# A change to a kernel

A Trainium2 kernel in raw Bass. Each change is traced through the code before it is run; then its result is given, and at the end why.

## The inputs

From the reference program:

~~~python
kernel_name = 'mk_gps_d1_gnn_r8_7035f7'
~~~

The reference program's inputs, by name, type and shape:

~~~text
x: float32 [6250, 256]
src: int32 [100000]
dst: int32 [100000]
edge_type_8: int32 [100000]
L0_gnn_bases: float32 [2, 30, 256, 256]
L0_gnn_coeffs: float32 [2, 8, 30]
L0_gnn_self_loops: float32 [2, 256, 256]
L0_mix_wq: float32 [256, 256]
L0_mix_bq: float32 [256]
L0_mix_wk: float32 [256, 256]
L0_mix_bk: float32 [256]
L0_mix_wv: float32 [256, 256]
L0_mix_bv: float32 [256]
L0_mix_wo: float32 [256, 256]
L0_mix_bo: float32 [256]
L0_ffn_router_w: float32 [32, 256]
L0_ffn_router_b: float32 [32]
L0_ffn_W1: float32 [32, 256, 64]
L0_ffn_b1: float32 [32, 64]
L0_ffn_W2: float32 [32, 64, 256]
L0_ffn_b2: float32 [32, 256]
~~~

## The kernel

This version passes the check below. Parts that the changes do not touch are left out, as marked.

~~~python
from contextlib import ExitStack
import numpy as np
import concourse.bass as bass
from concourse import mybir
F32 = mybir.dt.float32
F32R = mybir.dt.float32r
BF16 = mybir.dt.bfloat16
I32 = mybir.dt.int32
ALU = mybir.AluOpType
ACT = mybir.ActivationFunctionType
AX = mybir.AxisListType
ds = bass.ds
P = 128
N, D = 6250, 256
NB = -(-N // P)
NP = NB * P
LAST = N - (NB - 1) * P
H2 = D // P
# ... lines 19 to 21 left out
NBASE = 30
RW = R + 1
TPG = 4
NG = -(-NT // TPG)
# ... lines 26 to 38 stand in the diff
class Scope:
    def __init__(self, nc, ctx, tag):
        self.nc, self.ctx, self.tag = nc, ctx, tag
    def sb(self, name, shape, dt=F32):
        return self.ctx.enter_context(self.nc.sbuf_tensor(f"{self.tag}_{name}", shape, dt))
    def ps(self, name, shape, dt=F32):
        return self.ctx.enter_context(self.nc.psum_tensor(f"{self.tag}_{name}", shape, dt))
    def sem(self, name):
        return self.nc.alloc_semaphore(f"{self.tag}_{name}")
# ... lines 48 to 52 left out
class Shared:
    def __init__(self, nc, ctx):
        s = Scope(nc, ctx, "g")
        self.xT = s.sb("xT", [P, H2, NP])
# ... lines 57 to 60 left out
        self.iota = s.sb("iota", [P, P])
        self.ident = s.sb("ident", [P, P])
# ... lines 63 to 65 left out
        self.e_in, self.bi_out, self.bound_in, self.scattered = (s.sem(n) for n in ("e_in", "bi_out", "bound_in", "scattered"))
        self.landed = [[s.sem(f"landed{l}_{j}") for j in range(RG)] for l in range(2)]
        self.landed_back = [s.sem(f"landed_back{j}") for j in range(RG)]
        self.dve_own = s.sem("dve_own")
        self.xT_ps, self.xT_ok = s.sem("xT_ps"), s.sem("xT_ok")
        self.moved = [s.sem(f"moved{k}") for k in range(2)]
        self.agg_sems = {n: s.sem(n) for n in ("slot_ok", "groups_in", "gate", "ring_ok", "agg_ok", "agg_free",
                                               *(f"oh_ok{t}" for t in range(TPG)), *(f"oh_free{t}" for t in range(TPG)))}
        dram = lambda name, shape, dt: nc.dram_tensor(name, shape, dt).ap()
        self.table = [dram(f"table{l}", (NP * RW, D), F32) for l in range(2)]
# ... lines 76 to 83 stand in the diff
    IC = 8
    NS = D // 4 // IC
    HALVES = [slice(0, IC * D // 2), slice(IC * D // 2, IC * D)]
    with ExitStack() as ctx:
        s = Scope(nc, ctx, "pre")
# ... lines 89 to 91 left out
        st = s.sb("st", [P, 4, G])
# ... lines 93 to 96 left out
        before = s.sb("before", [P, NG - 1])
# ... lines 98 to 109 left out
        pT = s.ps("pT", [P, G, H2 * P])
        pw = s.ps("pw", [4 * R, IC * D])
        x_in, x_pad, io, const_ok = (s.sem(n) for n in ("x_in", "x_pad", "io", "const_ok"))
        e_in, bi_out, bound_in = g.e_in, g.bi_out, g.bound_in
        dve_own = g.dve_own
        var_ok, std_ok, xn_ok, xn_free = (s.sem(n) for n in ("var_ok", "std_ok", "xn_ok", "xn_free"))
        xT_ps, xT_psfree = s.sem("xT_ps"), s.sem("xT_psfree")
        bi_ok = s.sem("bi_ok")
        cf_zero, cf_in, bs_free, w_ps, w_psfree = (s.sem(n) for n in ("cf_zero", "cf_in", "bs_free", "w_ps", "w_psfree"))
        w_sb, w_out = s.sem("w_sb"), g.moved
        bs_in = [s.sem(f"bs_in{k}") for k in range(2)]
        bases = [a["L0_gnn_bases"][l].rearrange("b (q i) o -> q b (i o)", q=4) for l in range(2)]
        block = ctx.enter_context(nc.Block())
# ... lines 123 to 146 left out
            def load(l, c, k):
                take(eng, bs_free)
                for q in range(4):
                    eng.dma_start(bs[q * NBASE:(q + 1) * NBASE, k, :],
                                  bases[l][q, :, ds(c * (IC * D), IC * D)]).then_inc(bs_in[k], 16)
# ... lines 152 to 172 left out
            def seq(ins):
                ins.then_inc(dve_own, 1)
                take(eng, dve_own)
# ... lines 176 to 210 left out
        def _(eng):
            def weights(l, c, k):
                take(eng, bs_in[k], 64)
                for half in HALVES:
                    take(eng, w_psfree)
                    for n in range(half.start, half.stop, 512):
                        mm = nc.tensor.matmul(pw[:, n:n + 512], cf[:, l, :], bs[:, k, n:n + 512], start=True, stop=True)
                    mm.then_inc(w_ps, 1)
            def norm(c):
                take(eng, xn_ok)
                take(eng, xT_psfree)
                for j in range(G):
                    for h in range(H2):
                        mm = nc.tensor.transpose(pT[:, j, h * P:(h + 1) * P], xn[:, j, h * P:(h + 1) * P], g.ident[:, :])
                mm.then_inc(xT_ps, 1)
            eng.wait_ge(const_ok, 1)
            eng.wait_ge(cf_in, 128)
            steps(eng, weights, norm)
        @block.scalar
        def _(eng):
            def weights(l, c, k):
                take(eng, w_out[k], 64)
                for half in HALVES:
                    take(eng, w_ps)
                    nc.scalar.copy(wst[:, k, half], pw[:, half]).then_inc(w_sb, 1)
# ... lines 236 to 242 left out
            def norm(c):
                take(eng, var_ok)
                nc.scalar.activation(st[:, 3, :], st[:, 2, :], ACT.Sqrt).then_inc(std_ok, 1)
                take(eng, xT_ps)
                eng.sem_inc(xn_free, 1)
                for j in range(G):
                    ins = nc.scalar.copy(g.xT[:, :, ds(c * (G * P) + j * P, P)],
                                         pT[:, j, :].rearrange("p (h n) -> p h n", h=H2))
                ins.then_inc(xT_psfree, 1)
# ... lines 252 to 258 left out
def attention(nc, g, a):
    with ExitStack() as ctx:
# ... lines 261 to 270 left out
        kf = s.sb("kf", [P, 2, D])
        vb = s.sb("vb", [P, 2, H2, P + 2])
        mask = s.sb("mask", [P, P])
        kvd = s.sb("kvd", [P, H2, P])
# ... lines 275 to 281 stand in the diff
        p_ok, p_free, kt_ok, er_ok, kf_ok, kf_free = (s.sem(n) for n in ("p_ok", "p_free", "kt_ok", "er_ok", "kf_ok", "kf_free"))
        kv_done = s.sem("kv_done")
        row = lambda name: a[name].rearrange("(o d) -> o d", o=1).to_broadcast([P, D])
        mat = lambda name: a[name].rearrange("(h p) d -> p h d", p=P)
        with ExitStack() as c1:
            s1 = Scope(nc, c1, "att1")
# ... lines 288 to 291 left out
            def _(eng):
                eng.dma_start(wkv[:, :, 0:D], mat("L0_mix_wk")).then_inc(load, 16)
                eng.dma_start(wkv[:, :, D:2 * D], mat("L0_mix_wv")).then_inc(load, 16)
                eng.dma_start(bkv[:, 0:D], row("L0_mix_bk")).then_inc(load, 16)
                eng.dma_start(bkv[:, D:2 * D], row("L0_mix_bv")).then_inc(load, 16)
                eng.dma_start(wq[:, :, :], mat("L0_mix_wq")).then_inc(load, 16)
# ... lines 298 to 313 stand in the diff
                eng.sem_inc(cut_free, 2)
                with eng.Fori(0, NB // 2) as i:
                    copy(i * 2, 0)
                    copy(i * 2 + 1, 1)
                copy(NB - 1, 0)
            @block.tensor
            def _(eng):
                def project(b, k):
                    take(eng, p_free)
                    take(eng, cut_ok)
                    for h in range(H2):
                        mm = nc.tensor.matmul(pk[:, k, :], cut[:, k, h, :], wkv[:, h, :],
                                              start=(h == 0), stop=(h == H2 - 1))
                    mm.then_inc(p_ok, 1)
                def outer(k, first=False, last=False):
                    rows = LAST if last else P
                    take(eng, kf_ok)
                    for h in range(H2):
                        mm = nc.tensor.matmul(pkv[:, h, 0:P + 2], kf[0:rows, k, h * P:(h + 1) * P], vb[0:rows, k, h, :],
                                              start=first, stop=last, skip_group_check=True)
                    mm.then_inc(kv_done if last else kf_free, 1)
                eng.wait_ge(load, 128)
# ... lines 336 to 346 left out
            def _(eng):
                def seq(ins):
                    ins.then_inc(dve_own, 1)
                    take(eng, dve_own)
                def front(k):
# ... lines 352 to 354 left out
                    nc.vector.tensor_tensor(kt[:, k, :], pk[:, k, 0:D], bkv[:, 0:D], ALU.add).then_inc(kt_ok, 1)
                    nc.vector.tensor_tensor(vb[:, k, :, 0:P], pk[:, k, D:2 * D].rearrange("p (h n) -> p h n", h=H2),
                                            bkv[:, D:2 * D].rearrange("p (h n) -> p h n", h=H2), ALU.add).then_inc(p_free, 1)
                def back(k):
                    take(eng, er_ok)
                    nc.vector.scalar_tensor_tensor(out=kf[:, k, :], in0=ke[:, k, :], scalar=1.0, in1=kr[:, k, :],
                                                   op0=ALU.min, op1=ALU.add).then_inc(kf_ok, 1)
# ... lines 362 to 380 left out
            def _(eng):
                def block_k(k):
                    take(eng, kt_ok)
                    nc.scalar.activation(ke[:, k, :], kt[:, k, :], ACT.Exp)
                    nc.scalar.activation(kr[:, k, :], kt[:, k, :], ACT.Relu).then_inc(er_ok, 1)
                with eng.Fori(0, NB // 2):
                    block_k(0)
                    block_k(1)
                block_k(0)
        with ExitStack() as c2:
            queries_and_messages(nc, g, a, c2, wq, wo, bq, bo, kvd, ksd)
CHUNKS = [(n, min(n + 512, RW * D)) for n in range(0, RW * D, 512)]
# ... lines 393 to 400 left out
    def __init__(self, nc, s, g, l):
        self.nc, self.g, self.l = nc, g, l
        self.wr = s.sb("wr", [P, H2, RW, D])
        self.rows = s.sb("rows", [P, 2, RW * D])
        self.pm = s.ps("pm", [P, len(CHUNKS), 512])
        self.chunk_ok, self.chunk_free, self.rows_ok = s.sem("chunk_ok"), s.sem("chunk_free"), s.sem("rows_ok")
        self.stored = [s.sem(f"stored{k}") for k in range(2)]
    def multiply(self, eng, xT, first=0, end=len(CHUNKS)):
# ... lines 409 to 416 left out
    def multiply_split(self, eng, x, w, first=0, end=len(CHUNKS)):
# ... lines 418 to 425 left out
    def store(self, eng, b, k):
        take(eng, self.stored[k], 16)
        for n, (lo, hi) in enumerate(CHUNKS):
            take(eng, self.chunk_ok)
            ins = self.nc.scalar.copy(self.rows[:, k, lo:hi], self.pm[:, n, 0:hi - lo])
            ins.then_inc(self.chunk_free if hi < RW * D else self.rows_ok, 1)
        take(eng, self.rows_ok)
        eng.sem_inc(self.chunk_free, 1)
        eng.dma_start(table_rows(self.g, self.l, b), self.rows[:, k, :]).then_inc(self.stored[k], 16)
# ... lines 435 to 461 left out
    xb = s.sb("xb", [P, 2, D])
    ob = s.sb("ob", [P, 2, D])
# ... lines 464 to 466 left out
    dve_own = g.dve_own
    load, cut_ok, cut_free = s.sem("load"), s.sem("cut_ok"), s.sem("cut_free")
    high_ok, low_ok = s.sem("high_ok"), s.sem("low_ok")
    q_ok, q_free, qe_ok, qf_ok, nd_ok, oT_ok = (s.sem(n) for n in ("q_ok", "q_free", "qe_ok", "qf_ok", "nd_ok", "oT_ok"))
    o_ok, o_free, ob_ok, xb_free = (s.sem(n) for n in ("o_ok", "o_free", "ob_ok", "xb_free"))
    xb_in = [s.sem(f"xb_in{k}") for k in range(2)]
    ob_out = [s.sem(f"ob_out{k}") for k in range(2)]
    block = ctx.enter_context(nc.Block())
# ... lines 475 to 477 left out
        def load_x(b, k, rows=P):
            take(eng, xb_free)
            eng.dma_start(xb[0:rows, k, :], a["x"][ds(b * P, rows), :]).then_inc(xb_in[k], 16)
        def store(b, k):
            take(eng, ob_ok)
            eng.dma_start(g.base[ds(b * P, P), :], ob[:, k, :]).then_inc(ob_out[k], 16)
# ... lines 484 to 497 left out
    def _(eng):
        def step(b, k, prev):
            take(eng, cut_free)
            nc.gpsimd.tensor_copy(cut[:, k, :, :], g.xT[:, :, ds(b * P, P)]).then_inc(cut_ok, 1)
        eng.sem_inc(cut_free, 2)
        blocks_in_twos(eng, step)
# ... lines 504 to 554 left out
        def seq(ins):
            ins.then_inc(dve_own, 1)
            take(eng, dve_own)
# ... lines 558 to 604 left out
        self.oh = s.sb("oh", [P, TPG, P])
# ... lines 606 to 609 left out
        self.landed = g.landed[l]
        self.agg_ok, self.agg_free = sems["agg_ok"], sems["agg_free"]
        self.oh_ok = [sems[f"oh_ok{t}"] for t in range(TPG)]
# ... lines 613 to 694 left out
def gnn_first(nc, g, a):
    with ExitStack() as ctx:
# ... lines 697 to 701 left out
        xT = s.sb("xT", [P, H2, P])
        dm = s.sb("dm", [P, 1])
        pT = s.ps("pT", [P, 512])
        load, xn_ok, xn_free = (s.sem(n) for n in ("load", "xn_ok", "xn_free"))
        dve_own, xT_ps, xT_ok, own_in = g.dve_own, g.xT_ps, g.xT_ok, g.moved
        block = ctx.enter_context(nc.Block())
        @block.sync
        def _(eng):
            load_weights(eng, g, a, m.wr, 1, load)
            agg.count(eng)
        @block.gpsimd
        def _(eng):
            agg.gather(eng)
        @block.vector
        def _(eng):
            def seq(ins):
                ins.then_inc(dve_own, 1)
                take(eng, dve_own)
# ... lines 720 to 737 left out
        def _(eng):
            def step(b, k, prev):
# ... lines 740 to 744 left out
                for h in range(H2):
                    mm = nc.tensor.transpose(pT[:, h * P:(h + 1) * P], xn[:, h * P:(h + 1) * P], g.ident[:, :])
                mm.then_inc(xT_ps, 1)
            take(eng, agg.ring_ok)
            eng.wait_ge(load, 48)
# ... lines 750 to 754 left out
        def _(eng):
            def step(b, k, prev):
                rows = g.table[0][ds(b * (P * RW), P * RW), :].rearrange("(p r) d -> p r d", r=RW)
                eng.dma_start(own[:, k, :], rows[:, R, :]).then_inc(own_in[k], 16)
# ... lines 759 to 762 left out
                nc.scalar.copy(xT[:, :, :], pT[:, 0:D].rearrange("p (h n) -> p h n", h=H2)).then_inc(xT_ok, 1)
# ... lines 764 to 767 left out
def gnn_second(nc, g, a, r):
    with ExitStack() as ctx:
# ... lines 770 to 772 left out
        base = s.sb("base", [P, 2, D])
        sm = s.sb("sm", [P, D])
        xf = s.sb("xf", [P, 2, D])
        xfT = s.sb("xfT", [P, H2, P])
# ... lines 777 to 796 stand in the diff
            def seq(ins):
# ... lines 798 to 804 stand in the diff
                                                   in1=own[:, k, :], op0=ALU.mult, op1=ALU.add))
                eng.sem_inc(agg.agg_free, 1)
                take(eng, base_in[k], 16)
                seq(nc.vector.tensor_tensor(x2, sm[:, :], base[:, k, :], ALU.add))
# ... lines 809 to 827 stand in the diff
            def logits(k):
                take(eng, xf_ok)
                for h in range(H2):
                    mm = nc.tensor.transpose(pT[:, h * P:(h + 1) * P], xf[:, k, h * P:(h + 1) * P], g.ident[:, :])
                mm.then_inc(xT_ps, 1)
                take(eng, xfT_ok)
# ... lines 834 to 1156 stand in the diff
    padded = np.full((NTP * P,), fill, edges.dtype)
    padded[:NE] = edges
    return np.ascontiguousarray(padded.reshape(NTP, P).T)
def kernel(**inputs):
    import concourse.bacc as bacc
    from concourse.bass_utils import run_bass_kernel_spmd
    layout = dict(inputs)
    layout["src"] = by_partition(np.asarray(inputs["src"]), 0)
    layout["dst"] = by_partition(np.asarray(inputs["dst"]), PAD_DST)
    layout["edge_type_8"] = by_partition(np.asarray(inputs["edge_type_8"]), 0)
# ... lines 1167 to 1173 stand in the diff
        value = np.ascontiguousarray(value)
        arrays[f"in_{name}"] = value
        a[name] = nc.dram_tensor(f"in_{name}", value.shape, mybir.dt.from_np(value.dtype), kind="ExternalInput").ap()
    out = nc.dram_tensor("out", (N, D), F32, kind="ExternalOutput").ap()
    program(nc, a, out)
    result = run_bass_kernel_spmd(nc, [arrays], core_ids=[0])
    return result.results[0]["out"]
~~~

## The check

Each version is built for the chip and then run in the instruction-level simulator with its race detector on. The run must end, and the outputs must be finite and agree with the reference within bounds. A version can fail by a data race, a semaphore race, a deadlock, NaN or inf, wrong values, a read of memory that it has not written, or a refusal by the build. The simulator fills memory that was never written with NaN and refuses most reads of bytes that still belong to an earlier tile.

## Change 1, to the kernel above

~~~diff
--- before.py
+++ after.py
@@ -26,13 +26,14 @@
 NTP = NG * TPG
 RG = 8
 ROW = D + 4
+SKIP = 1 << 20
+XS = 8
 HD = 32
 E, HID = 32, 64
 MAXT = (NP + E * (P - 1)) // P
-TU = 4
 EPS = 1e-5
 PAD_DST = 8 * N
-assert MAXT % TU == 0
+assert MAXT % XS == 0
 def take(eng, sem, n=1):
     eng.wait_ge(sem, n)
     eng.sem_inc(sem, -n)
@@ -76,8 +77,7 @@
         self.wrel = dram("wrel", (2 * R, D * D), F32)
         self.bounds = dram("bounds", (P,), I32)
         self.base = dram("base", (NP, D), F32)
-        self.bucket = dram("bucket", ((MAXT + TU) * P, D), F32)
-        self.routed = dram("routed", (MAXT * P, D), F32)
+        self.bucket = dram("bucket", (MAXT * P, ROW), F32)
 def prepare(nc, g, a):
     G = 7
     NL = NB // G
@@ -275,7 +275,7 @@
         ksum = s.sb("ksum", [P, H2])
         ksd = s.sb("ksd", [P, H2, P])
         cut = s.sb("cut", [P, 2, H2, P])
-        zrow = s.sb("zrow", [P, D])
+        zrow = s.sb("zrow", [P, ROW])
         zrow_ok, zeroed = s.sem("zrow_ok"), s.sem("zeroed")
         cut_ok, cut_free = s.sem("cut_ok"), s.sem("cut_free")
         load, dve_own = s.sem("load"), g.dve_own
@@ -298,16 +298,16 @@
                 eng.dma_start(wo[:, :, :], mat("L0_mix_wo")).then_inc(load, 16)
                 eng.dma_start(bo[:, :], row("L0_mix_bo")).then_inc(load, 16)
                 eng.dma_start(bq[:, :], a["L0_mix_bq"]).then_inc(load, 16)
-                eng.wait_ge(zrow_ok, 1)
+                eng.wait_ge(zrow_ok, 2)
                 eng.dma_start(g.bucket.rearrange("(t p) d -> p t d", p=P),
-                              zrow[:, :].unsqueeze(1).to_broadcast([P, MAXT + TU, D])).then_inc(zeroed, 16)
-                eng.dma_start(g.routed[NB * P:MAXT * P, :].rearrange("(t p) d -> p t d", p=P),
-                              zrow[:, :].unsqueeze(1).to_broadcast([P, MAXT - NB, D])).then_inc(zeroed, 16)
-                eng.wait_ge(zeroed, 32)
+                              zrow[:, :].unsqueeze(1).to_broadcast([P, MAXT, ROW])).then_inc(zeroed, 16)
+                eng.wait_ge(zeroed, 16)
                 eng.wait_ge(load, 128)
             @block.gpsimd
             def _(eng):
                 nc.gpsimd.memset(zrow[:, :], 0.0).then_inc(zrow_ok, 1)
+                eng.wait_ge(zrow_ok, 1)
+                nc.gpsimd.memset(zrow[:, D:D + 1].bitcast(I32), SKIP).then_inc(zrow_ok, 1)
                 def copy(b, k):
                     take(eng, cut_free)
                     nc.gpsimd.tensor_copy(cut[:, k, :, :], g.xT[:, :, ds(b * P, P)]).then_inc(cut_ok, 1)
@@ -777,20 +777,27 @@
         rw = s.sb("rw", [P, H2, E])
         st = s.sb("st", [P, 12])
         eps = s.sb("eps", [P, 1])
+        rb = s.sb("rb", [P, E])
+        below = s.sb("below", [P, E])
+        lg = s.sb("lg", [P, E])
+        mx = s.sb("mx", [P, 2])
+        nodei = s.sb("nodei", [P, NB], I32)
         pT = s.ps("pT", [P, 512])
-        pl = s.ps("pl", [P, 512])
-        load, act_own = s.sem("load"), s.sem("act_own")
+        pl = s.ps("pl", [P, 2, 512])
+        load, node_ok = s.sem("load"), s.sem("node_ok")
         dve_own, xT_ps, xfT_ok, own_in = g.dve_own, g.xT_ps, g.xT_ok, g.moved
         var_ok, std_ok, xf_ok, xf_free = (s.sem(n) for n in ("var_ok", "std_ok", "xf_ok", "xf_free"))
-        xf_kept, lg_ok, lg_free = (s.sem(n) for n in ("xf_kept", "lg_ok", "lg_free"))
+        lg_ok, lg_free = s.sem("lg_ok"), s.sem("lg_free")
         base_in = [s.sem(f"base_in{k}") for k in range(2)]
         block = ctx.enter_context(nc.Block())
         @block.sync
         def _(eng):
             eng.dma_start(rw[:, :, :], a["L0_ffn_router_w"].rearrange("(h p) e -> p h e", p=P)).then_inc(load, 16)
+            eng.dma_start(rb[:, :], a["L0_ffn_router_b"].rearrange("(o d) -> o d", o=1).to_broadcast([P, E])).then_inc(load, 16)
             agg.count(eng)
         @block.gpsimd
         def _(eng):
+            eng.iota(nodei[:, :], [[P, NB]], base=0, channel_multiplier=1).then_inc(node_ok, 1)
             agg.gather(eng)
         @block.vector
         def _(eng):
@@ -798,7 +805,7 @@
                 ins.then_inc(dve_own, 1)
                 take(eng, dve_own)
             def finish(b, k):
-                x2 = r.x2[:, ds(b, 1), :].rearrange("p o d -> p (o d)")
+                x2 = r.x2[:, ds(b, 1), 0:D].rearrange("p o d -> p (o d)")
                 take(eng, agg.agg_ok)
                 take(eng, own_in[k], 16)
                 seq(nc.vector.scalar_tensor_tensor(out=sm[:, :], in0=agg.pagg[:, k, 0:D], scalar=g.dinv[:, ds(b, 1)],
@@ -809,19 +816,38 @@
                 seq(nc.vector.bn_stats(st[:, 0:6], x2))
                 nc.vector.bn_aggr(st[:, 6:8], st[:, 0:6]).then_inc(var_ok, 1)
                 take(eng, std_ok)
-                seq(nc.vector.reciprocal(st[:, 9:10], st[:, 8:9]))
-                take(eng, xf_free, 2)
-                seq(nc.vector.tensor_scalar(xf[:, k, :], x2, st[:, 6:7], st[:, 9:10], ALU.subtract, ALU.mult))
+                seq(nc.vector.reciprocal(st[:, 7:8], st[:, 8:9]))
+                take(eng, xf_free)
+                nc.vector.tensor_copy(r.x2[:, ds(b, 1), D + 1:D + 3], st[:, 6:8].unsqueeze(1))
+                seq(nc.vector.tensor_scalar(xf[:, k, :], x2, st[:, 6:7], st[:, 7:8], ALU.subtract, ALU.mult))
                 eng.sem_inc(xf_ok, 1)
-                eng.sem_inc(xf_kept, 1)
+            def choose(b, k):
+                take(eng, lg_ok)
+                seq(nc.vector.tensor_tensor(lg[:, :], pl[:, k, 0:E], rb[:, :], ALU.add))
+                eng.sem_inc(lg_free, 1)
+                seq(nc.vector.tensor_reduce(mx[:, 0:1], lg[:, :], AX.X, ALU.max))
+                seq(nc.vector.scalar_tensor_tensor(out=lg[:, :], in0=lg[:, :], scalar=mx[:, 0:1], in1=below[:, :],
+                                                   op0=ALU.is_equal, op1=ALU.mult))
+                seq(nc.vector.tensor_reduce(mx[:, 1:2], lg[:, :], AX.X, ALU.min))
+                seq(nc.vector.tensor_scalar(r.oh[:, ds(b * E, E)], below[:, :], mx[:, 1:2], None, ALU.is_equal))
+                seq(nc.vector.tensor_tensor(r.acc[:, ds(b * E + E, E)], r.acc[:, ds(b * E, E)], r.oh[:, ds(b * E, E)], ALU.add))
             def step(b, k, prev):
                 agg.onehots(eng, b, k, seq)
                 finish(b, k)
-            eng.sem_inc(xf_free, 4)
+                if prev:
+                    choose(b - 1, 1 - k)
+            eng.sem_inc(xf_free, 2)
+            eng.sem_inc(lg_free, 2)
             agg.begin(eng)
+            nc.vector.memset(r.acc[:, 0:E], 0.0)
+            nc.vector.tensor_scalar(below[:, :], g.iota[:, 0:E], -float(E), None, ALU.add)
+            eng.wait_ge(node_ok, 1)
+            nc.vector.tensor_copy(r.x2[:, :, D:D + 1].bitcast(I32), nodei[:, :].unsqueeze(2))
             seq(nc.vector.memset(eps[:, :], EPS))
+            eng.wait_ge(load, 32)
             agg.first_pair(eng, seq)
             blocks_in_twos(eng, step)
+            choose(NB - 1, (NB - 1) % 2)
             agg.end(eng)
         @block.tensor
         def _(eng):
@@ -834,323 +860,225 @@
                 eng.sem_inc(xf_free, 1)
                 take(eng, lg_free)
                 for h in range(H2):
-                    mm = nc.tensor.matmul(pl[:, 0:E], xfT[:, h, :], rw[:, h, :], start=(h == 0), stop=(h == H2 - 1))
+                    mm = nc.tensor.matmul(pl[:, k, 0:E], xfT[:, h, :], rw[:, h, :], start=(h == 0), stop=(h == H2 - 1))
                 mm.then_inc(lg_ok, 1)
             def step(b, k, prev):
                 agg.sum(eng, b, k)
                 if prev:
                     logits(1 - k)
             take(eng, agg.ring_ok)
-            eng.wait_ge(load, 16)
+            eng.wait_ge(load, 32)
             blocks_in_twos(eng, step)
             logits((NB - 1) % 2)
             eng.sem_inc(agg.groups_in, -NG)
         @block.scalar
         def _(eng):
-            def logits(b):
+            def turned():
                 take(eng, xT_ps)
                 nc.scalar.copy(xfT[:, :, :], pT[:, 0:D].rearrange("p (h n) -> p h n", h=H2)).then_inc(xfT_ok, 1)
-                take(eng, lg_ok)
-                nc.scalar.copy(r.lg[:, ds(b * E, E)], pl[:, 0:E]).then_inc(lg_free, 1)
             def step(b, k, prev):
                 rows = g.table[1][ds(b * (P * RW), P * RW), :].rearrange("(p r) d -> p r d", r=RW)
                 eng.dma_start(own[:, k, :], rows[:, R, :]).then_inc(own_in[k], 16)
                 eng.dma_start(base[:, k, :], g.base[ds(b * P, P), :]).then_inc(base_in[k], 16)
                 if prev:
-                    logits(b - 1)
+                    turned()
                 take(eng, var_ok)
                 nc.scalar.activation(st[:, 8:9], st[:, 7:8], ACT.Sqrt, bias=eps[:, :]).then_inc(std_ok, 1)
-                take(eng, xf_kept)
-                nc.scalar.copy(r.xf[:, ds(b, 1), :].rearrange("p o d -> p (o d)"), xf[:, k, :]).then_inc(act_own, 1)
-                take(eng, act_own)
-                eng.sem_inc(xf_free, 1)
-            eng.sem_inc(lg_free, 1)
             blocks_in_twos(eng, step)
-            logits(NB - 1)
+            turned()
 class Routed:
-    def __init__(self, s, g):
-        self.x2 = s.sb("x2", [P, NB, D])
-        self.xf = g.xT[:, :, :].rearrange("p h n -> p (h n)").rearrange("p (b d) -> p b d", d=D)
-        self.lg = s.sb("lg", [P, NB * E])
+    def __init__(self, s):
+        self.x2 = s.sb("x2", [P, NB, ROW])
+        self.oh = s.sb("oh", [P, NB * E], BF16)
+        self.acc = s.sb("acc", [P, (NB + 1) * E], BF16)
 def experts(nc, g, a, r, out):
-    NTL = MAXT + TU
-    NR = 7
     with ExitStack() as ctx:
         s = Scope(nc, ctx, "exp")
-        w1 = s.sb("w1", [P, E, H2 * HID + 1])
-        b1 = s.sb("b1", [HID, E])
-        w2 = s.sb("w2", [HID + 1, E, D])
+        less = s.sb("less", [P, E, E])
+        rank = s.sb("rank", [P, NB * E])
+        tl = s.sb("tl", [1, MAXT, E])
         tri = s.sb("tri", [P, P], BF16)
         one = s.sb("one", [P, P], BF16)
         cnt = s.sb("cnt", [P, 4, E])
         cnti = s.sb("cnti", [P, 2, E], I32)
         pos = s.sb("pos", [P, NB])
         posi = s.sb("posi", [P, NB], I32)
-        te = s.sb("te", [1, NTL])
-        tei = s.sb("tei", [1, NTL], I32)
-        rounds = s.sb("rounds", [1, 1], I32)
-        rdf = s.sb("rdf", [1, 1])
-        xb = s.sb("xb", [P, TU, D])
-        xbT = s.sb("xbT", [P, 2, H2, P])
-        ws = s.sb("ws", [P, TU, H2 * HID + 1])
+        te = s.sb("te", [1, MAXT])
+        tei = s.sb("tei", [1, MAXT], I32)
+        xb = s.sb("xb", [P, XS, ROW])
+        w1 = s.sb("w1", [P, XS, H2 * HID + 1])
+        w2 = s.sb("w2", [HID + 1, XS, D])
+        xf = s.sb("xf", [P, 4, D])
+        xT = s.sb("xT", [P, 2, H2, P])
         hT = s.sb("hT", [HID + 1, 2, P])
-        yb = s.sb("yb", [P, 2, D])
-        one_ok, w_in, oh_ok, rank_ps, cnt_ps, pos_ok = (s.sem(n) for n in (
-            "one_ok", "w_in", "oh_ok", "rank_ps", "cnt_ps", "pos_ok"))
-        rb_in = g.moved[0]
-        dve_own, xT_ps, xT_ok = g.dve_own, g.xT_ps, g.xT_ok
-        scattered, landed = g.scattered, g.landed_back
-        xb_free = s.sem("xb_free")
-        ws_ok, ws_free, h_ps, h_ok, hT_free, y_ps, y_done, y_free, y_ok = (s.sem(n) for n in (
-            "ws_ok", "ws_free", "h_ps", "h_ok", "hT_free", "y_ps", "y_done", "y_free", "y_ok"))
-        xb_in = [s.sem(f"xb_in{k}") for k in range(TU)]
-        yb_out = [s.sem(f"yb_out{k}") for k in range(2)]
-        yg_in, yg_free, ob_ok = s.sem("yg_in"), s.sem("yg_free"), s.sem("ob_ok")
-        ob_out = [s.sem(f"ob_out{k}") for k in range(NR)]
-        with ExitStack() as c1:
-            s1 = Scope(nc, c1, "exp1")
-            less = s1.sb("less", [P, E, E])
-            rank = s1.sb("rank", [P, NB * E])
-            tl = s1.sb("tl", [1, NTL, E])
-            rb = s1.sb("rb", [P, E])
-            mx = s1.sb("mx", [P, NB])
-            oh = s1.sb("oh", [P, NB * E], BF16)
-            acc = s1.sb("acc", [P, (NB + 1) * E], BF16)
-            pr = s1.ps("pr", [P, 4, 512])
-            pc = s1.ps("pc", [P, 512])
-            block = c1.enter_context(nc.Block())
-            cuts = [(lo, min(lo + 512, NB * E)) for lo in range(0, NB * E, 512)]
-            @block.sync
-            def _(eng):
-                eng.dma_start(rb[:, :], a["L0_ffn_router_b"].rearrange("(o d) -> o d", o=1).to_broadcast([P, E])).then_inc(rb_in, 16)
+        psum = s.ps("psum", [P, 8, 512])
+        pr, pc = psum, psum
+        pT, ph, py = psum[:, 0:2, :], psum[0:HID, 2:4, :], psum[:, 4:6, :]
+        one_ok, cnt_ps, rank_ps, pos_ok, tiles_ok, ones_ok = (s.sem(n) for n in (
+            "one_ok", "cnt_ps", "rank_ps", "pos_ok", "tiles_ok", "ones_ok"))
+        dve_own, scattered = g.dve_own, g.scattered
+        xf_ok, xT_ps, xT_ok, h_ps, h_ok, y_ps, y_ok, bank_ok = (s.sem(n) for n in (
+            "xf_ok", "xT_ps", "xT_ok", "h_ps", "h_ok", "y_ps", "y_ok", "bank_ok"))
+        x_in = [s.sem(f"x_in{k}") for k in range(2)]
+        w_in = [s.sem(f"w_in{k}") for k in range(XS)]
+        landed = [s.sem(f"landed{k}") for k in range(XS)]
+        block = ctx.enter_context(nc.Block())
+        cuts = [(lo, min(lo + 512, NB * E)) for lo in range(0, NB * E, 512)]
+        HX = XS // 2
+        @block.sync
+        def _(eng):
+            eng.wait_ge(tiles_ok, 1)
+            for c in range(MAXT // HX):
+                _, chosen = nc.values_load_multi_w_load_instructions(
+                    tei[0:1, c * HX:(c + 1) * HX], engines=[eng.engine], min_val=0, max_val=E - 1,
+                    skip_runtime_bounds_check_because="the tile's expert is limited to E - 1 when it is made")
+                lo = c % 2 * HX
+                if c >= 2:
+                    for u in range(HX):
+                        eng.wait_ge(landed[lo + u], 16 * (c // 2))
+                for u in range(HX):
+                    e = chosen[u]
+                    eng.dma_start(w1[:, lo + u:lo + u + 1, :], a["ffn_first"][ds(e, 1), :, :].rearrange("e p n -> p e n")
+                                  ).then_inc(w_in[lo + u], 16)
+                    eng.dma_start(w2[:, lo + u:lo + u + 1, :], a["ffn_second"][ds(e, 1), :, :].rearrange("e p n -> p e n")
+                                  ).then_inc(w_in[lo + u], 16)
+                if c == 0:
+                    eng.wait_ge(scattered, 16 * NB)
+                eng.dma_start(xb[:, lo:lo + HX, :], g.bucket[c * HX * P:(c + 1) * HX * P, :].rearrange("(t p) d -> p t d", p=P)
+                              ).then_inc(x_in[c % 2], 16)
+            for k in range(XS):
+                eng.wait_ge(landed[k], 16 * (MAXT // XS))
+        @block.gpsimd
+        def _(eng):
+            nc.gpsimd.memset(one[:, :], 1.0).then_inc(one_ok, 1)
+            eng.wait_ge(one_ok, 1)
+            nc.gpsimd.affine_select(out=tri[:, :], in_=one[:, :], compare_op=ALU.is_gt, fill=0.0, base=0,
+                                    pattern=[[1, P]], channel_multiplier=-1).then_inc(one_ok, 1)
+            eng.wait_ge(pos_ok, 1)
+            for b in range(NB):
+                eng.indirect_dma_start(g.bucket[:, :], bass.IndirectOffsetOnAxis(ap=posi[:, b:b + 1], axis=0),
+                                       r.x2[:, b, :], None).then_inc(scattered, 16)
+            for t in range(MAXT):
+                eng.wait_ge(y_ok, t + 1)
+                eng.indirect_dma_start(out[:, :], bass.IndirectOffsetOnAxis(ap=xb[:, t % XS, D:D + 1].bitcast(I32), axis=0),
+                                       xb[:, t % XS, 0:D], None, bounds_check=N - 1, oob_is_err=False
+                                       ).then_inc(landed[t % XS], 16)
+        @block.tensor
+        def _(eng):
+            def turn(t):
+                if t >= 2:
+                    eng.wait_ge(xT_ok, t - 1)
+                eng.wait_ge(xf_ok, t + 1)
                 for h in range(H2):
-                    eng.dma_start(w1[:, :, h * HID:(h + 1) * HID],
-                                  a["L0_ffn_W1"][:, h * P:(h + 1) * P, :].rearrange("e p n -> p e n")).then_inc(w_in, 16)
-                eng.dma_start(b1[:, :], a["L0_ffn_b1"]).then_inc(w_in, 16)
-                eng.dma_start(w2[0:HID, :, :], a["L0_ffn_W2"].rearrange("e n d -> n e d")).then_inc(w_in, 16)
-                eng.dma_start(w2[HID:HID + 1, :, :], a["L0_ffn_b2"].rearrange("(o e) d -> o e d", o=1)).then_inc(w_in, 16)
-            @block.gpsimd
-            def _(eng):
-                nc.gpsimd.memset(one[:, :], 1.0).then_inc(one_ok, 1)
-                eng.wait_ge(one_ok, 1)
-                nc.gpsimd.affine_select(out=tri[:, :], in_=one[:, :], compare_op=ALU.is_gt, fill=0.0, base=0,
-                                        pattern=[[1, P]], channel_multiplier=-1).then_inc(one_ok, 1)
-                eng.wait_ge(pos_ok, 1)
-                for b in range(NB):
-                    eng.indirect_dma_start(g.bucket[:, :], bass.IndirectOffsetOnAxis(ap=posi[:, b:b + 1], axis=0),
-                                           r.xf[:, b, :], None).then_inc(scattered, 16)
-                eng.wait_ge(scattered, 16 * NB)
-            @block.tensor
-            def _(eng):
-                eng.wait_ge(one_ok, 2)
-                eng.wait_ge(oh_ok, 1)
-                nc.tensor.matmul(pc[:, 0:E], one[:, :], acc[:, NB * E:(NB + 1) * E], start=True, stop=True).then_inc(cnt_ps, 1)
-                for n, (lo, hi) in enumerate(cuts):
-                    nc.tensor.matmul(pr[:, n, 0:hi - lo], tri[:, :], oh[:, lo:hi], start=True, stop=False)
-                    mm = nc.tensor.matmul(pr[:, n, 0:hi - lo], one[:, :], acc[:, lo:hi], start=False, stop=True)
-                mm.then_inc(rank_ps, 1)
-            @block.vector
-            def _(eng):
-                def seq(ins):
-                    ins.then_inc(dve_own, 1)
-                    take(eng, dve_own)
-                nc.vector.memset(w1[HID:P, :, H2 * HID:], 0.0)
-                nc.vector.memset(hT[HID:HID + 1, :, :], 1.0)
-                row = g.iota[:, 0:E]
-                seq(nc.vector.tensor_tensor(less[:, :, :], row.unsqueeze(1).to_broadcast([P, E, E]),
-                                            row.unsqueeze(2).to_broadcast([P, E, E]), ALU.is_lt))
-                lg = r.lg[:, :].rearrange("p (b e) -> p b e", e=E)
-                most = mx[:, :].unsqueeze(2).to_broadcast([P, NB, E])
-                eng.wait_ge(rb_in, 16)
-                seq(nc.vector.tensor_tensor(lg, lg, rb[:, :].unsqueeze(1).to_broadcast([P, NB, E]), ALU.add))
-                seq(nc.vector.tensor_reduce(mx[:, :], lg, AX.X, ALU.max))
-                seq(nc.vector.tensor_tensor(lg, lg, most, ALU.is_equal))
-                seq(nc.vector.scalar_tensor_tensor(out=lg, in0=lg, scalar=-2.0 * E,
-                                                   in1=row.unsqueeze(1).to_broadcast([P, NB, E]), op0=ALU.mult, op1=ALU.add))
-                seq(nc.vector.tensor_reduce(mx[:, :], lg, AX.X, ALU.min))
-                seq(nc.vector.tensor_tensor(oh[:, :].rearrange("p (b e) -> p b e", e=E), lg, most, ALU.is_equal))
-                seq(nc.vector.memset(acc[:, 0:E], 0.0))
-                for b in range(NB):
-                    seq(nc.vector.tensor_tensor(acc[:, (b + 1) * E:(b + 2) * E], acc[:, b * E:(b + 1) * E],
-                                                oh[:, b * E:(b + 1) * E], ALU.add))
-                eng.sem_inc(oh_ok, 1)
-                take(eng, cnt_ps)
-                seq(nc.vector.tensor_scalar(cnt[:, 0, :], pc[:, 0:E], float(P - 1), None, ALU.add))
-                seq(nc.vector.tensor_copy(cnti[:, 0, :], cnt[:, 0, :]))
-                seq(nc.vector.tensor_scalar(cnti[:, 1, :], cnti[:, 0, :], 7, None, ALU.logical_shift_right))
-                seq(nc.vector.tensor_copy(cnt[:, 1, :], cnti[:, 1, :]))
-                seq(nc.vector.tensor_tensor(less[:, :, :], less[:, :, :], cnt[:, 1, :].unsqueeze(1).to_broadcast([P, E, E]),
-                                            ALU.mult))
-                seq(nc.vector.tensor_reduce(cnt[:, 2, :], less[:, :, :], AX.X, ALU.add))
-                seq(nc.vector.tensor_scalar(cnt[:, 3, :], cnt[:, 2, :], float(P), None, ALU.mult))
-                take(eng, rank_ps)
-                for n, (lo, hi) in enumerate(cuts):
-                    w = (hi - lo) // E
-                    ins = nc.vector.tensor_tensor(rank[:, lo:hi].rearrange("p (b e) -> p b e", e=E),
-                                                  pr[:, n, 0:hi - lo].rearrange("p (b e) -> p b e", e=E),
-                                                  cnt[:, 3, :].unsqueeze(1).to_broadcast([P, w, E]), ALU.add)
-                seq(ins)
-                seq(nc.vector.tensor_tensor(rank[:, :], rank[:, :], oh[:, :], ALU.mult))
-                seq(nc.vector.tensor_reduce(pos[:, :], rank[:, :].rearrange("p (b e) -> p b e", e=E), AX.X, ALU.add))
-                nc.vector.tensor_copy(posi[:, :], pos[:, :]).then_inc(pos_ok, 1)
-                seq(nc.vector.tensor_tensor(cnt[:, 0, :], cnt[:, 1, :], cnt[:, 2, :], ALU.add))
-                seq(nc.vector.tensor_tensor(tl[:, :, :], cnt[0:1, 0, :].unsqueeze(1).to_broadcast([1, NTL, E]),
-                                            g.iota[0:1, 0:NTL].unsqueeze(2).to_broadcast([1, NTL, E]), ALU.is_le))
-                seq(nc.vector.tensor_reduce(te[:, :], tl[:, :, :], AX.X, ALU.add))
-                seq(nc.vector.tensor_scalar(tei[:, :], te[:, :], float(E - 1), None, ALU.min))
-                seq(nc.vector.tensor_scalar(rdf[:, :], cnt[0:1, 0, E - 1:E], float(TU - 1), None, ALU.add))
-                seq(nc.vector.tensor_copy(rounds[:, :], rdf[:, :]))
-                seq(nc.vector.tensor_scalar(rounds[:, :], rounds[:, :], 2, None, ALU.logical_shift_right))
-                eng.wait_ge(w_in, 80)
-                nc.vector.tensor_copy(w1[0:HID, :, H2 * HID:], b1[:, :].unsqueeze(2))
-        with ExitStack() as c2:
-            s2 = Scope(nc, c2, "exp2")
-            pT = s2.ps("pT", [P, 2, 512])
-            ph = s2.ps("ph", [HID, 2, 512])
-            py = s2.ps("py", [P, 2, 512])
-            block = c2.enter_context(nc.Block())
-            def stages(eng, ahead, middle, back):
-                n = eng.value_load(rounds[0:1, 0:1], min_val=1, max_val=MAXT // TU)
-                ahead(0, 0)
-                ahead(1, 1)
-                middle(0, 0)
-                with eng.Fori(0, n) as i:
-                    for u in range(TU):
-                        ahead(i * TU + u + 2, (u + 2) % TU)
-                        middle(i * TU + u + 1, (u + 1) % TU)
-                        back(i * TU + u, u)
-            def nothing(t, u):
-                pass
-            def expert(eng, t):
-                return eng.value_load(tei[0:1, ds(t, 1)], min_val=0, max_val=E - 1)
-            @block.sync
-            def _(eng):
-                def load(t, u):
-                    take(eng, xb_free)
-                    eng.dma_start(xb[:, u, :], g.bucket[ds(t * P, P), :]).then_inc(xb_in[u], 16)
-                n = eng.value_load(rounds[0:1, 0:1], min_val=1, max_val=MAXT // TU)
-                eng.sem_inc(xb_free, TU)
-                for u in range(TU):
-                    load(u, u)
-                with eng.Fori(0, n) as i:
-                    for u in range(TU):
-                        load(i * TU + u + TU, u)
-                        take(eng, y_ok)
-                        eng.dma_start(g.routed[ds((i * TU + u) * P, P), :], yb[:, u % 2, :]).then_inc(yb_out[u % 2], 16)
-                for u in range(2, TU):
-                    eng.wait_ge(xb_in[u], 16)
-            @block.gpsimd
-            def _(eng):
-                def weights(t, u):
-                    e = expert(eng, t)
-                    take(eng, ws_free)
-                    nc.gpsimd.tensor_copy(ws[:, u, :].unsqueeze(1), w1[:, ds(e, 1), :]).then_inc(ws_ok, 1)
-                eng.sem_inc(ws_free, TU)
-                stages(eng, nothing, weights, nothing)
-            @block.tensor
-            def _(eng):
-                def ahead(t, u):
-                    take(eng, xb_in[u], 16)
-                    for h in range(H2):
-                        mm = nc.tensor.transpose(pT[:, u % 2, h * P:(h + 1) * P], xb[:, u, h * P:(h + 1) * P], g.ident[:, :])
-                    mm.then_inc(xT_ps, 1)
-                def middle(t, u):
-                    k = u % 2
-                    take(eng, ws_ok)
-                    take(eng, xT_ok)
-                    for h in range(H2):
-                        mm = nc.tensor.matmul(ph[:, k, 0:P], ws[:, u, h * HID:(h + 1) * HID], xbT[:, k, h, :],
-                                              start=(h == 0), stop=(h == H2 - 1))
-                    mm.then_inc(h_ps, 1)
-                def back(t, u):
-                    k = u % 2
-                    e = expert(eng, t)
-                    take(eng, h_ok)
-                    eng.sem_inc(ws_free, 1)
-                    take(eng, y_free)
-                    nc.tensor.matmul(py[:, k, 0:D], hT[:, k, :], w2[:, ds(e, 1), :].rearrange("p o d -> p (o d)"),
-                                     start=True, stop=True).then_inc(y_ps, 1)
-                stages(eng, ahead, middle, back)
-            @block.scalar
-            def _(eng):
-                def ahead(t, u):
-                    take(eng, xT_ps)
-                    eng.sem_inc(xb_free, 1)
-                    nc.scalar.copy(xbT[:, u % 2, :, :], pT[:, u % 2, 0:D].rearrange("p (h n) -> p h n", h=H2)).then_inc(xT_ok, 1)
-                def middle(t, u):
-                    take(eng, h_ps)
-                    take(eng, hT_free)
-                    k = u % 2
-                    nc.scalar.activation(hT[0:HID, k, :], ph[:, k, 0:P], ACT.Relu,
-                                         bias=ws[0:HID, u, H2 * HID:]).then_inc(h_ok, 1)
-                stages(eng, ahead, middle, nothing)
-            @block.vector
-            def _(eng):
-                def back(t, u):
-                    take(eng, y_ps)
-                    eng.sem_inc(hT_free, 1)
-                    take(eng, yb_out[u % 2], 16)
-                    nc.vector.tensor_scalar(yb[:, u % 2, :], py[:, u % 2, 0:D], 0.0, None, ALU.max).then_inc(y_done, 1)
-                    take(eng, y_done)
-                    eng.sem_inc(y_free, 1)
-                    eng.sem_inc(y_ok, 1)
-                eng.sem_inc(hT_free, 2)
-                eng.sem_inc(y_free, 2)
-                for k in range(2):
-                    eng.sem_inc(yb_out[k], 16)
-                stages(eng, nothing, nothing, back)
-                for k in range(2):
-                    eng.wait_ge(yb_out[k], 16)
-        with ExitStack() as c3:
-            s3 = Scope(nc, c3, "exp3")
-            yg = s3.sb("yg", [P, NR, D])
-            ob = s3.sb("ob", [P, NR, D])
-            block = c3.enter_context(nc.Block())
-            @block.sync
-            def _(eng):
-                with eng.Fori(0, NB // NR) as i:
-                    for j in range(NR):
-                        eng.wait_ge(landed[j], i * 16 + 16)
-                        eng.sem_inc(yg_in, 1)
-            @block.gpsimd
-            def _(eng):
-                for b in range(NB):
-                    if b >= NR:
-                        take(eng, yg_free)
-                    eng.indirect_dma_start(yg[:, b % NR, :], None, g.routed[:, :],
-                                           bass.IndirectOffsetOnAxis(ap=posi[:, b:b + 1], axis=0)
-                                           ).then_inc(landed[b % NR], 16)
-            @block.vector
-            def _(eng):
-                for j in range(NR):
-                    eng.sem_inc(ob_out[j], 16)
-                with eng.Fori(0, NB // NR) as i:
-                    for j in range(NR):
-                        take(eng, yg_in)
-                        take(eng, ob_out[j], 16)
-                        nc.vector.tensor_tensor(ob[:, j, :].unsqueeze(1), yg[:, j, :].unsqueeze(1), r.x2[:, ds(i * NR + j, 1), :],
-                                                ALU.add).then_inc(ob_ok, 1)
-            @block.scalar
-            def _(eng):
-                def store(b, j, rows=P):
-                    take(eng, ob_ok)
-                    eng.sem_inc(yg_free, 1)
-                    eng.dma_start(out[ds(b * P, rows), :], ob[0:rows, j, :]).then_inc(ob_out[j], 16)
-                with eng.Fori(0, NB // NR - 1) as i:
-                    for j in range(NR):
-                        store(i * NR + j, j)
-                for j in range(NR):
-                    b = NB - NR + j
-                    store(b, j, LAST if b == NB - 1 else P)
-                for j in range(NR):
-                    eng.wait_ge(ob_out[j], 16)
+                    mm = nc.tensor.transpose(pT[:, t % 2, h * P:(h + 1) * P], xf[:, t % 4, h * P:(h + 1) * P], g.ident[:, :])
+                mm.then_inc(xT_ps, 1)
+            def hidden(t):
+                u = t % XS
+                eng.wait_ge(w_in[u], 32 * (t // XS + 1))
+                if t >= 2:
+                    eng.wait_ge(h_ok, t - 1)
+                eng.wait_ge(xT_ok, t + 1)
+                for h in range(H2):
+                    mm = nc.tensor.matmul(ph[:, t % 2, 0:P], w1[:, u, h * HID:(h + 1) * HID], xT[:, t % 2, h, :],
+                                          start=(h == 0), stop=(h == H2 - 1))
+                mm.then_inc(h_ps, 1)
+            def result(t):
+                if t >= 2:
+                    eng.wait_ge(y_ok, t - 1)
+                eng.wait_ge(h_ok, t + 1)
+                nc.tensor.matmul(py[:, t % 2, 0:D], hT[:, t % 2, :], w2[:, t % XS, :], start=True, stop=True).then_inc(y_ps, 1)
+            eng.wait_ge(one_ok, 2)
+            nc.tensor.matmul(pc[:, 4, 0:E], one[:, :], r.acc[:, NB * E:(NB + 1) * E], start=True, stop=True).then_inc(cnt_ps, 1)
+            for n, (lo, hi) in enumerate(cuts):
+                nc.tensor.matmul(pr[:, n, 0:hi - lo], tri[:, :], r.oh[:, lo:hi], start=True, stop=False)
+                mm = nc.tensor.matmul(pr[:, n, 0:hi - lo], one[:, :], r.acc[:, lo:hi], start=False, stop=True)
+            mm.then_inc(rank_ps, 1)
+            eng.wait_ge(bank_ok, 1)
+            for t in range(MAXT + 2):
+                if t < MAXT:
+                    turn(t)
+                if 1 <= t <= MAXT:
+                    hidden(t - 1)
+                if t >= 2:
+                    result(t - 2)
+        @block.vector
+        def _(eng):
+            V = nc.vector
+            def seq(ins):
+                ins.then_inc(dve_own, 1)
+                take(eng, dve_own)
+            def norm(t):
+                if t % HX == 0:
+                    eng.wait_ge(x_in[t // HX % 2], 16 * (t // XS + 1))
+                if t >= 4:
+                    eng.wait_ge(xT_ps, t - 3)
+                x = xb[:, t % XS, :]
+                V.tensor_scalar(xf[:, t % 4, :], x[:, 0:D], x[:, D + 1:D + 2], x[:, D + 2:D + 3],
+                                ALU.subtract, ALU.mult).then_inc(xf_ok, 1)
+            def result(t):
+                eng.wait_ge(y_ps, t + 1)
+                x = xb[:, t % XS, 0:D]
+                V.scalar_tensor_tensor(out=x, in0=py[:, t % 2, 0:D], scalar=0.0, in1=x, op0=ALU.max, op1=ALU.add).then_inc(y_ok, 1)
+            row = g.iota[:, 0:E]
+            V.memset(hT[HID:HID + 1, :, :], 1.0).then_inc(ones_ok, 1)
+            seq(V.tensor_tensor(less[:, :, :], row.unsqueeze(1).to_broadcast([P, E, E]),
+                                row.unsqueeze(2).to_broadcast([P, E, E]), ALU.is_lt))
+            eng.wait_ge(cnt_ps, 1)
+            seq(V.tensor_scalar(cnt[:, 0, :], pc[:, 4, 0:E], float(P - 1), None, ALU.add))
+            seq(V.tensor_copy(cnti[:, 0, :], cnt[:, 0, :]))
+            seq(V.tensor_scalar(cnti[:, 1, :], cnti[:, 0, :], 7, None, ALU.logical_shift_right))
+            seq(V.tensor_copy(cnt[:, 1, :], cnti[:, 1, :]))
+            seq(V.tensor_tensor(less[:, :, :], less[:, :, :], cnt[:, 1, :].unsqueeze(1).to_broadcast([P, E, E]), ALU.mult))
+            seq(V.tensor_reduce(cnt[:, 2, :], less[:, :, :], AX.X, ALU.add))
+            seq(V.tensor_scalar(cnt[:, 3, :], cnt[:, 2, :], float(P), None, ALU.mult))
+            eng.wait_ge(rank_ps, 1)
+            for n, (lo, hi) in enumerate(cuts):
+                w = (hi - lo) // E
+                ins = V.tensor_tensor(rank[:, lo:hi].rearrange("p (b e) -> p b e", e=E),
+                                      pr[:, n, 0:hi - lo].rearrange("p (b e) -> p b e", e=E),
+                                      cnt[:, 3, :].unsqueeze(1).to_broadcast([P, w, E]), ALU.add)
+            seq(ins)
+            eng.sem_inc(bank_ok, 1)
+            seq(V.tensor_tensor(rank[:, :], rank[:, :], r.oh[:, :], ALU.mult))
+            seq(V.tensor_reduce(pos[:, :], rank[:, :].rearrange("p (b e) -> p b e", e=E), AX.X, ALU.add))
+            V.tensor_copy(posi[:, :], pos[:, :]).then_inc(pos_ok, 1)
+            seq(V.tensor_tensor(cnt[:, 0, :], cnt[:, 1, :], cnt[:, 2, :], ALU.add))
+            seq(V.tensor_tensor(tl[:, :, :], cnt[0:1, 0, :].unsqueeze(1).to_broadcast([1, MAXT, E]),
+                                g.iota[0:1, 0:MAXT].unsqueeze(2).to_broadcast([1, MAXT, E]), ALU.is_le))
+            seq(V.tensor_reduce(te[:, :], tl[:, :, :], AX.X, ALU.add))
+            V.tensor_scalar(tei[:, :], te[:, :], float(E - 1), None, ALU.min).then_inc(tiles_ok, 1)
+            for t in range(3):
+                norm(t)
+            for t in range(MAXT):
+                if t + 3 < MAXT:
+                    norm(t + 3)
+                result(t)
+        @block.scalar
+        def _(eng):
+            def turned(t):
+                eng.wait_ge(xT_ps, t + 1)
+                if t >= 2:
+                    eng.wait_ge(h_ps, t - 1)
+                nc.scalar.copy(xT[:, t % 2, :, :], pT[:, t % 2, 0:D].rearrange("p (h n) -> p h n", h=H2)).then_inc(xT_ok, 1)
+            def hidden(t):
+                if t >= 2:
+                    eng.wait_ge(y_ps, t - 1)
+                eng.wait_ge(h_ps, t + 1)
+                nc.scalar.activation(hT[0:HID, t % 2, :], ph[:, t % 2, 0:P], ACT.Relu,
+                                     bias=w1[0:HID, t % XS, H2 * HID:]).then_inc(h_ok, 1)
+            eng.wait_ge(ones_ok, 1)
+            for t in range(MAXT + 1):
+                if t < MAXT:
+                    turned(t)
+                if t >= 1:
+                    hidden(t - 1)
 def program(nc, a, out):
     with ExitStack() as ctx:
         g = Shared(nc, ctx)
         prepare(nc, g, a)
         attention(nc, g, a)
         gnn_first(nc, g, a)
-        r = Routed(Scope(nc, ctx, "rt"), g)
+        r = Routed(Scope(nc, ctx, "rt"))
         gnn_second(nc, g, a, r)
         experts(nc, g, a, r, out)
 def by_partition(edges, fill):
@@ -1167,7 +1095,11 @@
     layout["L0_gnn_coeffs"] = np.asarray(inputs["L0_gnn_coeffs"]).transpose(0, 2, 1)
     layout["L0_mix_bq"] = np.asarray(inputs["L0_mix_bq"]).reshape(H2, P).T
     layout["L0_ffn_router_w"] = np.asarray(inputs["L0_ffn_router_w"]).T
-    layout["L0_ffn_b1"] = np.asarray(inputs["L0_ffn_b1"]).T
+    first = np.zeros((E, P, H2 * HID + 1), np.float32)
+    first[:, :, :H2 * HID] = np.asarray(layout.pop("L0_ffn_W1")).reshape(E, H2, P, HID).transpose(0, 2, 1, 3).reshape(E, P, H2 * HID)
+    first[:, :HID, H2 * HID] = np.asarray(layout.pop("L0_ffn_b1"))
+    layout["ffn_first"] = first
+    layout["ffn_second"] = np.concatenate([np.asarray(layout.pop("L0_ffn_W2")), np.asarray(layout.pop("L0_ffn_b2"))[:, None, :]], 1)
     nc = bacc.Bacc("TRN2", target_bir_lowering=False, num_devices=1)
     arrays, a = {}, {}
     for name, value in layout.items():
~~~

### Trace

1. Hunks in order.
   - Constants: `SKIP`, `XS = 8`; `TU` goes.
   - DRAM: `bucket` becomes `(MAXT * P, ROW)`; `routed` goes.
   - Attention: `zrow` has ROW columns, a second memset, `zrow_ok` 2, `zeroed` 16.
   - `gnn_second` allocation: `rb`, `below`, `lg`, `mx`, `nodei`, a two-bank `pl`, `node_ok`; `act_own` and `xf_kept` go.
   - `gnn_second` code: statistics go into `r.x2`, `choose` is new on Vector, and the Scalar copies to `r.xf` and `r.lg` go.
   - `Routed`: `x2 [P, NB, ROW]`, `oh`, `acc`.
   - `experts`: rewritten as one block with eight PSUM banks and slots of `XS`.
   - Host: `ffn_first`, `ffn_second`.

2. Numbers. N = 6250, so NB = 49, NP = 6272 and MAXT = (6272 + 32*127)//128 = 80. 80 % 8 = 0. The sum of rounded-up expert tiles is at most 80, so `bucket` has enough rows. ROW = 260.

3. `zrow`: memset all, wait 1, then memset column 256 as I32, then `wait_ge(zrow_ok, 2)`. The wait between the two Pool writes orders them. The DMA finishes before the block ends, by `wait_ge(zeroed, 16)`. Closed.

4. Statistics. Does `reciprocal(st[:, 7:8], ...)` overwrite the variance before Scalar reads it? Vector first takes `std_ok`, which the Sqrt raises on completion. The reciprocal is under `seq`, so the copy of `st[:, 6:8]` into columns 257:259 sees mean and reciprocal. The following `seq(tensor_scalar)` is later on the strict FIFO Vector queue. Closed.

5. `xfT` without Scalar's old `take(eng, lg_ok)`. Can Scalar overwrite `xfT` while block b-1's matmuls read it? It first takes `xT_ps` of block b. That increment is on a transpose issued after the matmuls, and the Trainium skill's TensorE page says matmuls start and complete in program order. `pT` is held by `take(eng, xfT_ok)`. Closed.

6. Credits. `xf_free` starts at 2, with one taken by `finish` and one returned by `logits`. `lg_free` starts at 2 for the two banks of `pl`, returned after the `seq` read. At b = 2, `finish` needs only the initial two plus block 0's return, which PE gave in step 1. After the loop `logits(0)` (48 % 2 = 0) meets `choose(48, 0)`. No cycle. `own` for block b is loaded after `var_ok` of b-1, by which time Vector has finished block b-2.

7. `choose`: `below` is -32..-1. The mask times `below` leaves the lowest-index maximum as the minimum, and the others are 0 or larger. `oh` is one-hot. `acc` counts at most 49, exact in BF16. `load` now waits 32 for two DMAs. Closed.

8. PSUM in `experts`. `cuts` covers 1568 columns in banks 0 to 3, and `pc` is bank 4. PE waits `bank_ok`, which follows the `seq` after the last `pr` read, before it reuses banks 0 to 5. Later, `turn(2)` waits `xT_ok >= 1`, `hidden(2)` waits `h_ok >= 1` and `result(2)` waits `y_ok >= 1`, so each bank has been read first. Closed.

9. Ring of eight slots. For c = 2, sync waits `landed[0..3] >= 16`. Vector's `norm(8)` comes at t = 5, after results 0 to 4, so tiles 0 to 3 can land. At the middle c = 10 the wait is 80, five uses. At c = 19 it is 144, nine uses of slots 4 to 7; the final wait is 160. `x_in[0]` asks 16 for tile 0, 32 for tile 8. `w_in` asks 32 per use, and its two DMAs are both covered by the full count. `norm(4)` waits `xT_ps >= 1`, which frees `xf[0]`. No deadlock.

10. Last trips: PE t = 81 runs `result(79)`. Scalar t = 80 runs `hidden(79)`. Vector t = 77..79 runs only `result`. Each count reaches 80. The ones row of `hT` precedes `h_ok` through `ones_ok`.

11. Semaphore count, as `alloc_semaphore` shows no release: the expert part had 6+1+9+4+2+3+7 = 32 and now has 6+8+2+8+8 = 32. `gnn_second` falls by one. No new pressure.

12. Output. Node ids are `P*b + p`. Pad rows carry SKIP or 6250..6271, and `bounds_check=N - 1` excludes them. Each real node occurs once, so every output row is written. The host layout `reshape(E, H2, P, HID).transpose(0, 2, 1, 3)` matches `w1[:, u, h * HID:(h + 1) * HID]`. `b1` is in column 128 and `b2` in row 64. Closed.

13. Who writes all 260 columns of `r.x2`? `finish` writes `0:D`, that is 0..255. The node copy writes `D:D + 1`, that is 256. The statistics copy writes `D + 1:D + 3`, that is 257 and 258. Does any line write 259? `Routed` only allocates, and there is no memset of `r.x2` in the printed changes. The unchanged hidden lines predate the wider tensor and the old `x2` had no such column.

14. The scatter in `experts` reads `r.x2[:, b, :]`, the whole row of 260 elements, for b = 0..48. So column 259 is read in every block, at byte 1036 of each 1040-byte row, on 128 partitions. The zeroing of `bucket` does not help, since that is the destination. The value is later carried to `xb[:, :, 259]`. There, `norm` uses 0:256, 257 and 258, while the output scatter uses 256 and 0:256. The values would therefore come out right, but the DMA itself reads memory under this tensor that nothing wrote.

15. Weighing. Ordering, credits, banks and arithmetic close. The remaining fault is certain on every schedule: the first scatter reads an unwritten fourth tail column. The check lists a read of memory the kernel has not written. The doubt is whether a plain DMA of such bytes is refused, given that no arithmetic consumes them. The forecast is a refused read at the first scatter from `r.x2`.

Verdict before the run: it reads memory that it has not written, or goes out of bounds (chance of passing: 40 in 100).

### Result

The version read memory that it had not written, or went out of bounds.

~~~text
RuntimeError: Attempt to read data for sbuf tensor rt_x2 (id: 78) accessed memory that's potentially conflicting with
  - gnn0_wr (line 44, 
~~~

## Trying a fix

Steps 13 and 14 found this: `rt_x2` is `r.x2`, whose column 259 nothing writes, so in the refused read those bytes still belong to `gnn0_wr`. The message is cut after "(line 44, ". A Vector memset of that column before the blocks keeps the whole-row scatter.

~~~diff
--- before.py
+++ after.py
@@ -841,4 +841,5 @@
             agg.begin(eng)
             nc.vector.memset(r.acc[:, 0:E], 0.0)
+            nc.vector.memset(r.x2[:, :, D + 3:ROW], 0.0)
             nc.vector.tensor_scalar(below[:, :], g.iota[:, 0:E], -float(E), None, ALU.add)
             eng.wait_ge(node_ok, 1)
~~~

The memset writes column 259 for all 49 blocks, and columns 0 to 258 already have writers, so the scatter reads only written bytes. It touches no byte of the other writes, and the later `seq` calls on Vector complete after it. No semaphore or space is added. What remains is a fault that the refused read hid, in the expert ring or in the output scatter with its skipped rows. Chance of passing: 82 in 100.

The patched version passed the check.

The pass confirms that the missing write to column 259 was the fault that stopped the run, and no second fault showed in the expert ring or the output scatter; the patched version was not run on a chip. The memset cures the unwritten read, keeps the whole change and adds only one Vector write. The cause's "nothing writes" leaned on left-out lines, and the pass bears it out. That the scatter is the refused reader stays likely, as the message names no instruction.

## Why change 1 failed

The deciding rule is that the simulator refuses most reads of bytes which still belong to an earlier tile. It comes from the stated check. Before the change, `x2` was `[P, NB, D]`, `finish` filled every column of it, and the scatter's source was `r.xf`, whose rows of D columns the Scalar copy filled. No row had a tail column without a writer.

On a chip only the checker's objection would remain. The stale word travels through `bucket` into `xb`, and `norm`, `result` and the output scatter use only columns 0 to 258. That follows from the code; not run on a chip.

The trace in hindsight. The forecast was right, and steps 13 and 14 decided it. Step 13 leaned on left-out lines when it said the hidden lines "predate the wider tensor"; the pass of the patched version bears that out. Step 7 was loose where it called the other values "0 or larger": a tied maximum of higher index gives a negative value above the minimum, which leaves the one-hot as the step says. The doubt in step 15, whether a plain DMA of bytes that no arithmetic consumes is refused, is very likely settled for this simulator by the failure and by the pass with one added memset, though the message leaves the scatter as the likely reader.

To carry over. When a change widens a row to carry extra fields and then moves whole rows by DMA, add up the columns each writer fills against the full row width, padding included, especially where the buffer reuses a closed scope's space.
